# A change to a kernel

A Trainium2 kernel in raw Bass for eight cores. Each change is traced through the code before it is run; then its result is given, and at the end why.

## The inputs

From the reference program:

~~~python
kernel_name = 'mk_adaln_d2_jaxref_r8_2eeb36'
~~~

The reference program's inputs, by name, type and shape, before any split over the cores:

~~~text
L0_attn_x: float32 [16, 512, 128]
L0_attn_Wq: float32 [128, 512]
L0_attn_Wk: float32 [128, 512]
L0_attn_Wv: float32 [128, 512]
L0_attn_Wout: float32 [512, 128]
L0_attn_bout: float32 [128]
L0_ffn_w_gate: float32 [128, 8]
L0_ffn_w_expert: float32 [128, 128]
L0_ffn_b_expert: float32 [128]
L0_c: float32 [16, 128]
L0_wmod: float32 [128, 768]
L1_attn_Wq: float32 [128, 128]
L1_attn_Wk: float32 [128, 128]
L1_attn_Wv: float32 [128, 128]
L1_attn_bias_table: float32 [255, 16]
L1_attn_ln_gamma: float32 [128]
L1_attn_ln_beta: float32 [128]
L1_ffn_w_router: float32 [128, 8]
L1_ffn_w_gating: float32 [128, 8]
L1_ffn_w_gate: float32 [8, 128, 512]
L1_ffn_w_up: float32 [8, 128, 512]
L1_ffn_w_down: float32 [8, 512, 128]
L1_c: float32 [16, 128]
L1_wmod: float32 [128, 768]
~~~

## The kernel

This version passes the check below. Parts that the changes do not touch are left out, as marked.

~~~python
import numpy as np
import concourse.bass as bass
from concourse import mybir
from concourse.alu_op_type import AluOpType as ALU
from contextlib import ExitStack
F32 = mybir.dt.float32
F32R = mybir.dt.float32r
I32 = mybir.dt.int32
ACT = mybir.ActivationFunctionType
X = mybir.AxisListType.X
CORES = 8
BATCHES, S, D = 16, 512, 128
OWN = BATCHES // CORES
# ... lines 14 to 16 left out
P = 128
NC = S // P
# ... lines 19 to 29 left out
E1, FF = 8, 512
FC = FF // P
TEMP = 0.1
NH = 3
NU = 3
NF = E1 * FC
WARM = 11
LATE1 = ((), (0,), (1, 2), (3,), (4, 5), (6,), (7,), ())
def path_steps(total):
    first, last = total - OWN, total - 1
    steps, mixture = [], []
    def add(k, *s):
        steps.append((k, s))
# ... lines 43 to 65 left out
    def mix():
        if any(s[0] == "gu" for _, s in mixture):
            steps.append(mixture.pop(0))
            if mixture[0][1][0] == "down":
                steps.append(mixture.pop(0))
    for s in (("load",), ("init", 0), ("ln", 0), ("lnb", 0), ("init", 1), ("ht", 0), ("scb",),
              ("proj0", 0), ("v0", 0), ("v0", 1), ("gates",), ("xp",)):
# ... lines 73 to 78 left out
    for k in range(total):
        for p in range(PAIRS):
            maxima, turned = ahead(k, p)
            prev = (k, p - 1) if p else (k - 1, PAIRS - 1)
            for jc in range(NC):
# ... lines 84 to 97 left out
                if jc == 1 and 0 < PAIRS * k + p <= E1:
                    add(k, "expert", PAIRS * k + p - 1)
                if jc in (1, 2):
                    n = len(maxima) // 2
                    steps.extend(maxima[n * (jc - 1):n * jc])
                if jc == 3:
                    steps.append(turned)
# ... lines 105 to 109 left out
                if k < last:
# ... lines 111 to 116 left out
    for n, (k, g) in enumerate(groups):
        prev, nxt = groups[n - 1] if n else None, groups[n + 1] if n + 1 < len(groups) else None
        for jc in range(NC):
            for hp in range(2):
                add(k, "sc1", g, jc, hp)
                if n == jc == hp == 0:
                    add(last, "pv0", PAIRS - 1, NC - 1)
# ... lines 124 to 133 left out
                if n == 2 and not hp:
                    after0(last, (2, jc))
                if hp == 1:
                    if n == 0 and jc == 1:
                        add(last, "z0", PAIRS - 1)
                    if n == 0 and jc > 1:
                        add(last, ("zt", "rz0")[jc - 2], PAIRS - 1)
                    if n == 1:
                        after0(last, (1, jc))
                    if n == 2:
                        before1(last, (2, jc))
# ... lines 145 to 154 left out
                    if n == G + 1 and jc < 3:
                        add(first, *(("lnb", 4), ("ht", 3), ("route",))[jc])
                        if jc == 2:
                            mixture = mixture_steps(first)
                if k == last and g:
                    mix()
        if nxt:
            add(nxt[0], "mt1", nxt[1])
        if n + 2 < len(groups):
            add(groups[n + 2][0], "proj1", groups[n + 2][1])
# ... lines 165 to 180 stand in the diff
SIDE = {"gates", "mt0", "z0", "out0", "count", "full", "pos"}
def on_side(k, s, first):
    return s[0] in SIDE or (s[0] == "ht" and s[1] < 2) or (s[0] in ("mt1", "d1") and k == first)
class Batch:
    def __init__(self, path, k):
        self.path, self.k, self.col = path, k, path.cols[k]
        self.prefix, self.first, self.last = path.prefix(k), k == path.counted, k == len(path.cols) - 1
        self.par = k % 2
class Path:
    def __init__(self, cols):
        self.cols, self.counted, self.last = cols, len(cols) - OWN, len(cols) - 1
        self.steps = path_steps(len(cols))
        self.batches = [Batch(self, k) for k in range(len(cols))]
        self.slot, self.before, last, n = {}, {}, [None] * (NU + 1), 0
        for use in self.steps:
            if use[1][0] in UNITS:
                u = NU if on_side(*use, self.counted) else n % NU
                n += u < NU
                self.slot[use], self.before[use], last[u] = u, last[u], use
        self.last_aside = last[NU]
# ... lines 201 to 204 left out
JOINED = SHORT.steps.index((EARLY + 1, ("sc0", 0, 0)))
assert SHORT.steps[:JOINED] == LONG.steps[:JOINED] and (len(LONG.cols) - len(SHORT.cols)) % 6 % 3 == 0
class Signal:
    def __init__(self, sem, per, early, base=0):
        self.sem, self.per, self.early, self.base = sem, per, early, base
    def at(self, path, batch, n=0):
        assert -self.per <= n < self.per
        if n < 0:
            batch, n = batch - 1, n + self.per
        if batch < 0:
            return self.base
        has = self.early if path.prefix(batch) else self.per
        before = sum(self.early if path.prefix(k) else self.per for k in range(batch))
        return self.base + before + min(n + 1, has)
class Chain:
    def __init__(self, sem):
        self.sem, self.n = sem, 0
    def add(self):
        self.n += 1
        return 1
def build_program(nc, x, cT, wmod, wqkv0, wout0, bout0, wg0, we0, be0, wqk1, wv1T, table, t_last,
                  gamma, beta, wr1, wgu1, wd1, counted, out):
    ctx = ExitStack()
    with ctx:
        def sb(name, shape, dt=F32):
            return ctx.enter_context(nc.sbuf_tensor(name, shape, dt))
        def sem(name):
            return ctx.enter_context(nc.semaphore(name))
# ... lines 233 to 235 left out
        wo = sb("wo", [P, PAIRS, D])
        bo = sb("bo", [P, D])
        wg = sb("wg", [P, E0])
        we = sb("we", [P, D])
        be = sb("be", [P, D])
        w1 = sb("w1", [P, 2, 2, G, 3, QR], F32R)
        wv = sb("wv", [P, D])
        biasd = sb("biasd", [P, H1, 2 * P])
        tlast = sb("tlast", [P, H1])
        wr = sb("wr", [P, 2, E1])
        wgu = sb("wgu", [P, E1, 2, FF])
        wd = sb("wd", [P, E1, FC, D])
        wgate = sb("wgate", [P, 2, 2, D])
# ... lines 249 to 256 left out
        gam = sb("gam", [P, D])
        bet = sb("bet", [P, D])
        xin = sb("xin", [P, NC, D])
        gates = sb("gates", [P, 2, 4, D])
# ... lines 261 to 268 left out
        nrm = sb("nrm", [P, NC, D])
        h32 = sb("h32", [P, S])
        hT = sb("hT", [P, 2, S], F32R)
        xres = sb("xres", [P, 2, NC, D])
# ... lines 273 to 280 left out
        att = sb("att", [P, NC, D])
# ... lines 282 to 284 left out
        sm = sb("sm", [P, NC, 2, E1])
        sm2 = sb("sm2", [P, NC, 2, E1])
        sm3 = sb("sm3", [P, NC, E1])
        sc4 = sb("sc4", [P, 8, NC])
        cs = sb("cs", [P, NC, E0])
        oh = sb("oh", [P, NC, E0])
        ks = sb("ks", [P, S], F32R)
        rz1 = sb("rz1", [P, NC, HG])
        fT = sb("fT", [P, 2, S], F32R)
        cw = sb("cw", [P, 2, NC, E1])
# ... lines 295 to 300 stand in the diff
        X1 = [xs[:, i, :] for i in range(2)]
        K1 = [qk[:, i, :, :, :].rearrange("p a b n -> p (a b) n") for i in range(2)]
        OT = [oT[:, 0:2, :].rearrange("p a n -> p (a n)")[:, 0:S + 2 * P],
              oT[:, 2:4, :].rearrange("p a n -> p (a n)")[:, 0:S + 2 * P]]
        pairs_out = [hs[:, 0, :], hs[:, 1, :], oT[:, 2, :], oT[:, 3, :], oT[:, 0, :], oT[:, 1, :]]
        rz0 = th[:, 0, :]
        rzb = th[:, 1, :]
        zt = acc[:, :, :].rearrange("p c d -> p (c d)")
        scb = hs[:, 2, 0:2 * P].rearrange("p (l m) -> p l m", l=2)
        gbo = hs[:, 2, 2 * P:3 * P]
        gbe = hs[:, 2, 3 * P:4 * P]
        half = att
        vt = PS[:, 0, :].rearrange("p (c d) -> p c d", c=NC)
        gbeta = PS[:, 1, 0:D]
        tv = [PS[:, 1, (1 + i) * D:(2 + i) * D] for i in range(2)]
# ... lines 316 to 319 left out
        raw1 = xres[:, 1, 0:2, :]
# ... lines 321 to 323 left out
        t0 = xres[0:H1, 1, 2, 0:1]
# ... lines 325 to 327 left out
        side = ctx.enter_context(nc.psum_tensor("Y", [P, 1, S], F32))
        ring.append(side)
        Y = side[:, 0, :].rearrange("p (c d) -> p c d", c=NC)
# ... lines 331 to 374 left out
        gu_ps = signal("gu_ps", NF, 0)
        down_ps = signal("down_ps", NF, 0)
# ... lines 377 to 392 left out
        wshi_up = signal("wshi_up", 2 * E1, 0)
        th_up = signal("th_up", NF, 0)
# ... lines 395 to 411 left out
        xf_up = signal("xf_up", 1, 0)
        rt_up = signal("rt_up", 1, 0)
        cw_up = signal("cw_up", 1, 0)
        hs_up = signal("hs_up", NF, 0)
        gs_up = signal("gs_up", NF, 0)
# ... lines 417 to 422 stand in the diff
        dve_a = Chain(sem("vector_a"))
        scb_up = signal("scb_up", 1, 1)
        xp_up = signal("xp_up", 1, 1)
        rstd_up = {n: signal(f"rstd_up{n}", 1, int(n < 2)) for n in range(5)}
        ps0_up = signal("ps0_up", 3 * PAIRS, 3 * PAIRS)
# ... lines 428 to 433 left out
        ws_up = signal("ws_up", 2 * E1, 0)
# ... lines 435 to 437 left out
        def freed_by(s):
            k = s[0]
            if k == "gates":
# ... lines 441 to 483 left out
            return gs_up, s[1]
        def run(eng, parts, chains=()):
            def walk(path, steps):
                for k, step in steps:
                    if step[0] in parts:
                        parts[step[0]](path.batches[k], *step[1:])
            walk(SHORT, SHORT.steps[:JOINED])
            counts = [c.n for c in chains]
            eng.wait_ge(flag_up.sem, flag_up.at(SHORT, EARLY - 1))
            with eng.If(eng.value_load(flag[0:1, 0:1], min_val=0, max_val=1) < 1):
                walk(SHORT, SHORT.steps[JOINED:])
            with eng.Else():
                for c, n in zip(chains, counts):
                    c.n = n
                walk(LONG, LONG.steps[JOINED:])
        def unit(ph, *s):
            return ring[ph.path.slot[ph.k, s]]
        def products(ph, e):
            return O[:, :].rearrange("p (c d) -> p c d", c=NC) if e % 2 and (ph.last or e == E1 - 1) else Y
        def turn(ph, n):
            return (n if ph.first else NF + n) % NH
        def pieces(ph, n):
            if n == NF - 2:
                return [] if ph.last else [(ph.path.batches[ph.k + 1], 0)]
# ... lines 508 to 511 left out
        def normed(ph, n):
            return xin[:, :, :] if n == 0 else att[:, :, :] if n == 3 else xres[:, ph.par, :, :]
        block = ctx.enter_context(nc.Block())
        @block.sync
        def _(sp):
# ... lines 517 to 545 left out
            def expert(ph, e):
                sp.dma_start(wgu[:, e, :, :], wgu1[:, e, :, :]).then_inc(s_ffn, 16)
                sp.dma_start(wd[:, e, :, :], wd1[:, e, :, :]).then_inc(s_ffn, 16)
# ... lines 549 to 554 left out
            def down(ph, n):
                if n == NF - 1:
                    for i in range(2):
                        rows = slice(2 * i, 2 * i + 2)
                        sp.wait_ge(fout_up.sem, fout_up.at(ph.path, ph.k, i))
                        sp.dma_start(ov[ph.col - BEFORE][:, rows, :], acc[:, rows, :]).then_inc(stored.sem, 16)
# ... lines 561 to 563 left out
        def _(pool):
# ... lines 565 to 585 left out
            def scb_step(ph):
# ... lines 587 to 589 left out
                pool.tensor_copy(scb, sT[:, :, ph.col:ph.col + 1].broadcast_to([P, 2, P])).then_inc(scb_up.sem, 1)
            def xp(ph):
# ... lines 592 to 596 left out
                pool.tensor_tensor(gbo, gates[:, ph.par, 0, :], bo[:, :], ALU.mult).then_inc(pool_a.sem, pool_a.add())
                pool.wait_ge(pool_a.sem, pool_a.n)
                pool.tensor_tensor(xres[:, ph.par, :, :], xin[:, :, :], gbo.unsqueeze(1).broadcast_to([P, NC, D]),
                                   ALU.add).then_inc(xp_up.sem, 1)
            def ln(ph, n):
# ... lines 602 to 604 left out
                pool.tensor_tensor(shift[:, :], negmean[:, :], rstd[:, :], ALU.mult).then_inc(rstd_up[n].sem, 1)
# ... lines 606 to 616 left out
            def gate0(ph):
                if ph.first:
                    pool.wait_ge(s_small, 160)
                pool.tensor_tensor(gbe, gates[:, ph.par, 1, :], be[:, :], ALU.mult).then_inc(pool_a.sem, pool_a.add())
                pool.wait_ge(pool_a.sem, pool_a.n)
                pool.wait_ge(y0_up.sem, y0_up.at(ph.path, ph.k))
                pool.tensor_tensor(nrm[:, :, :], nrm[:, :, :], gbe.unsqueeze(1).broadcast_to([P, NC, D]), ALU.add
                                   ).then_inc(yb_up.sem, 1)
            def v1(ph):
                t, last = ph.k, ph.path.last
                if ph.first:
                    pool.wait_ge(pv0_ps.sem, pv0_ps.at(ph.path, last, NC * PAIRS - 1))
                    pool.memset(V1[:, :, :, DH1:DH1 + 1], 1.0).then_inc(s_ones, 1)
                    pool.wait_ge(z0_ps.sem, z0_ps.at(ph.path, last, PAIRS - 1))
# ... lines 631 to 633 left out
                pool.tensor_tensor(vt.rearrange("p c (h m) -> p c h m", h=H1), V1[:, :, :, 0:DH1],
                                   tlast[:, :].unsqueeze(1).unsqueeze(3).broadcast_to([P, NC, H1, DH1]),
                                   ALU.mult).then_inc(vt_up.sem, 1)
            def tv_step(ph):
                t, gate = ph.k, gates[:, ph.par, 2, :]
                pool.tensor_tensor(gbeta, gate, bet[:, :], ALU.mult).then_inc(pool_a.sem, pool_a.add())
                pool.wait_ge(pool_a.sem, pool_a.n)
                pool.tensor_tensor(gate, gate, gam[:, :], ALU.mult).then_inc(g1_up.sem, 1)
                pool.wait_ge(nrm_up[2].sem, nrm_up[2].at(ph.path, t))
                pool.tensor_tensor(xres[:, ph.par, :, :], xres[:, ph.par, :, :],
                                   gbeta.unsqueeze(1).broadcast_to([P, NC, D]), ALU.add
                                   ).then_inc(xb_up.sem, 1)
            def proj1(ph, g):
                t = ph.k
                pool.wait_ge(lo1_up.sem, lo1_up.at(ph.path, t, 2 * g + 1))
                pool.wait_ge(s_rows, 3)
                for h in range(HG):
                    pool.tensor_scalar(K1[g % 2][:, h, :], as32(ks[:, :]), mask[:, h:h + 1], 1.0,
                                       ALU.mult, ALU.mult).then_inc(km_up.sem, 1)
# ... lines 653 to 658 stand in the diff
            pool.wait_ge(s_gconst, 22)
            run(pool, {"scb": scb_step, "xp": xp, "ln": ln,
                    "sum0": sum0, "gate0": gate0, "v1": v1,
                       "tv": tv_step, "proj1": proj1, "post1": post1, "gu": gu},
                [pool_a])
        @block.scalar
        def _(act):
            ID, EXP, TANH, COPY = ACT.Identity, ACT.Exp, ACT.Tanh, ACT.Copy
            act.wait_ge(s_c, 16)
            act.activation(cth, craw, TANH, scale=0.5).then_inc(s_th, 1)
            def init(ph, n):
                if n == 0:
                    act.wait_ge(s_const, 1)
                    act.activation(onesr[:, :], ones[:, :], COPY).then_inc(s_ones0, 1)
                if n == 1:
                    act.wait_ge(s_wq, 16)
                    for q in w0_parts:
                        act.activation(w0[:, 0, q], raw0[:, q], COPY).then_inc(s_whi, 1)
            def ht(ph, l):
                t, u, col = ph.k, unit(ph, "ht", l), ph.col
# ... lines 679 to 682 left out
                if l != 1:
                    to = hT if l < 3 else fTs[1 - ph.first]
                    act.activation(to[:, 0, :], u[:, 0, :], ID, bias=b, scale=c).then_inc(hhi_up[l].sem, 1)
                act.activation(h32[:, :], u[:, 0, :], ID, bias=b, scale=c).then_inc(h32_up[l].sem, 1)
            def lnb(ph, n):
                src = normed(ph, n)
                act.wait_ge(rstd_up[n].sem, rstd_up[n].at(ph.path, ph.k))
                for c in range(NC):
                    i = act.activation(nrm[:, c, :], src[:, c, :], ID, bias=shift[:, c:c + 1], scale=rstd[:, c:c + 1])
# ... lines 692 to 694 left out
            def v0(ph, i):
                act.wait_ge(v0_ps.sem, v0_ps.at(ph.path, ph.k, i))
                act.wait_ge(pv0_ps.sem, pv0_ps.at(ph.path, ph.k, -1))
                act.activation(V[:, 2 * i:2 * i + 2, :], unit(ph, "v0", i)[:, :, :], COPY).then_inc(v0_up.sem, 1)
            def proj0(ph, p):
                act.wait_ge(proj0_ps.sem, proj0_ps.at(ph.path, ph.k, p))
                act.activation(qk[:, p % 2, 0, :, :], unit(ph, "proj0", p)[:, :, :], COPY).then_inc(hi0_up.sem, 1)
            def mt0(ph, p):
                act.wait_ge(mt0_ps.sem, mt0_ps.at(ph.path, ph.k, p))
                act.activation(mrow[:, p % 2, :], unit(ph, "mt0", p)[:, 0, :], COPY).then_inc(m0_up.sem, 1)
            def sc0(ph, p, jc):
# ... lines 706 to 711 left out
                act.activation(Pt[:, jc, :, :], unit(ph, "sc0", p, jc)[:, :, :], EXP,
                               scale=SCALE0).then_inc(p0_up.sem, 1)
            def pv0(ph, p, jc):
# ... lines 715 to 720 left out
                act.activation(pairs_out[q % len(pairs_out)], O[:, :], COPY).then_inc(oc0_up.sem, 1)
            def z0(ph, p):
                act.wait_ge(z0_ps.sem, z0_ps.at(ph.path, ph.k, p))
                act.wait_ge(o0_up.sem, o0_up.at(ph.path, ph.k, p - 1))
                act.activation(rz0, unit(ph, "z0", p)[:, 0, :], COPY).then_inc(zc_up.sem, 1)
            def zt_step(ph, p):
                act.wait_ge(rz_up.sem, rz_up.at(ph.path, ph.k, p))
                act.activation(rzb.rearrange("p (b c) -> p b c", c=QR),
                               rzs[:, :].unsqueeze(2).broadcast_to([P, S // QR, QR]), COPY).then_inc(rzb_up.sem, 1)
# ... lines 730 to 732 left out
            def v1(ph):
                act.wait_ge(v1_ps.sem, v1_ps.at(ph.path, ph.k))
                if ph.first:
                    act.wait_ge(pv0_ps.sem, pv0_ps.at(ph.path, ph.path.last, NC * PAIRS - 1))
# ... lines 737 to 740 left out
                u = unit(ph, "v1")
                act.activation(V1[:, :, :, 0:DH1], u[:, 0, :].rearrange("p (c h m) -> p c h m", c=NC, h=H1),
                               COPY).then_inc(v1_up.sem, 1)
            def tv_step(ph):
                act.wait_ge(tv_ps.sem, tv_ps.at(ph.path, ph.k))
                act.activation(tv[1 - ph.first], unit(ph, "tv")[:, 0, 0:D], COPY).then_inc(tv_up.sem, 1)
            def proj1(ph, g):
                t = ph.k
                act.wait_ge(proj1_ps.sem, proj1_ps.at(ph.path, t, g))
                u = unit(ph, "proj1", g)
                act.activation(X1[g % 2][0:96, :], u[0:96, 0, :], COPY).then_inc(hi1_up.sem, 1)
                act.wait_ge(km_up.sem, km_up.at(ph.path, t, HG * g - 1))
                act.activation(ks[0:96, :], u[0:96, 1, :], COPY).then_inc(hi1_up.sem, 1)
            def mt1(ph, g):
                act.wait_ge(mt1_ps.sem, mt1_ps.at(ph.path, ph.k, g))
                act.activation(X1[g % 2][96:100, :], unit(ph, "mt1", g)[0:4, 0, :], COPY).then_inc(m1_up.sem, 1)
            def sc1(ph, g, jc, hp):
# ... lines 758 to 761 left out
                else:
                    act.wait_ge(pv0_ps.sem, pv0_ps.at(ph.path, ph.path.last, NC * (PAIRS - 1) + n))
                    act.wait_ge(ps0_up.sem, ps0_up.at(ph.path, ph.path.last, 3 * PAIRS - 1))
                act.activation(Pt[:, n % 4, :, :], unit(ph, "sc1", g, jc, hp)[:, :, :], EXP,
                               scale=SCALE1).then_inc(p1_up.sem, 1)
            def d1(ph, g):
# ... lines 768 to 771 left out
                act.activation(OT[g % 2][:, 0:S], O[:, :], COPY).then_inc(ot1_up.sem, 1)
                act.wait_ge(d1_ps.sem, d1_ps.at(ph.path, t, g))
                act.activation(OT[g % 2][:, S:S + 2 * P], unit(ph, "d1", g)[:, 0, 2 * P - 1::-1], COPY).then_inc(ot1_up.sem, 1)
            def weights(ph, m):
                if m == 0:
                    act.wait_ge(s_ffn, 32 * E1)
                hi_parts(ph, m)
            def route(ph):
                act.wait_ge(rt_up.sem, rt_up.at(ph.path, ph.k))
                act.activation(sm2[:, :, 0, :], sm[:, :, 0, :], EXP).then_inc(er_up.sem, 1)
                act.activation(sm2[:, :, 1, :], sm[:, :, 1, :], EXP, scale=1.0 / TEMP).then_inc(er_up.sem, 1)
# ... lines 783 to 788 stand in the diff
                if n >= 2 or not ph.first:
                    act.wait_ge(hs_up.sem, hs_up.at(ph.path, f, n - 2))
                act.activation(th[:, n % 2, :], unit(ph, "gu", n)[:, 0, :], TANH, scale=0.5).then_inc(th_up.sem, 1)
                for b, m in pieces(ph, n):
                    hi_parts(b, m)
            def hi_parts(ph, m):
# ... lines 795 to 799 left out
                act.activation(ws[:, i, 0, :, :], wgu[:, e, :, q * 256:(q + 1) * 256], COPY
                               ).then_inc(wshi_up.sem, 1)
            run(act, {"init": init, "weights": weights, "lnb": lnb, "norm1": norm1, "ht": ht, "v0": v0, "proj0": proj0, "mt0": mt0, "sc0": sc0,
                    "pv0": pv0, "z0": z0, "zt": zt_step, "gate0": gate0, "v1": v1,
                      "tv": tv_step, "proj1": proj1, "mt1": mt1, "sc1": sc1, "d1": d1, "route": route, "gu": gu})
        @block.vector
        def _(dve):
            dve.memset(ones[:, :], 1.0).then_inc(s_const, 1)
            dve.memset(as32(xs[96:128, :, :]), 0.0).then_inc(s_rows, 1)
            def init(ph, n):
                if n == 0:
                    dve.wait_ge(s_th, 1)
                    dve.scalar_tensor_tensor(cth, cth, 1.0, craw, ALU.add, ALU.mult).then_inc(s_silu, 1)
                    dve.wait_ge(s_silu, 1)
                    dve.tensor_scalar(sT[:, :, :], cth, 0.5, None, ALU.mult).then_inc(s_silu, 1)
# ... lines 815 to 825 left out
                if n == 3:
                    dve.wait_ge(s_w1, 16)
                    for k in range(2):
                        r = (raw1[:, k, :].rearrange("p (g m) -> p g m", g=G).unsqueeze(2)
                             .broadcast_to([P, G, 3, QR]))
# ... lines 831 to 840 left out
            def gates_step(ph):
                t, n = ph.k, 1 if ph.prefix else 4
                dve.wait_ge(gates_ps.sem, gates_ps.at(ph.path, t))
                gp = unit(ph, "gates")[:, 0, 0:n * D].rearrange("p (k d) -> p k d", k=n)
                g, hv = gates[:, ph.par, 0:n, :], half[:, 0:n, :]
                dve.tensor_scalar(hv, gp, 0.0, 0.5, ALU.is_ge, ALU.subtract).then_inc(A.sem, A.add())
                dve.wait_ge(A.sem, A.n)
                dve.scalar_tensor_tensor(g, hv, 4.0, gp, ALU.mult, ALU.mult).then_inc(A.sem, A.add())
                dve.wait_ge(A.sem, A.n)
                dve.scalar_tensor_tensor(g, g, 0.5, hv, ALU.max, ALU.mult).then_inc(gates_up.sem, 1)
            def ln(ph, n):
# ... lines 852 to 862 left out
                dve.tensor_scalar(negmean[:, :], mv[:, :, 0], -1.0, None, ALU.mult)
# ... lines 864 to 870 left out
            def proj0(ph, p):
                i = p % 2
                dve.wait_ge(hi0_up.sem, hi0_up.at(ph.path, ph.k, p))
                dve.tensor_tensor(qk[:, i, 1, :, :], unit(ph, "proj0", p)[:, :, :], as32(qk[:, i, 0, :, :]),
                                  ALU.subtract).then_inc(lo0_up.sem, 1)
            def max0(ph, p, k):
                t = ph.k
                dve.wait_ge(max0_ps.sem, max0_ps.at(ph.path, t, 4 * p + k))
                dve.tensor_reduce(nm0[:, k, 0:65:64], unit(ph, "max0", p, k)[:, :, :], X,
# ... lines 880 to 887 left out
            def rz0_step(ph, p):
# ... lines 889 to 893 left out
                dve.tensor_tensor(o, o, rz0, ALU.mult).then_inc(o0_up.sem, 1)
            def wide(g):
                return g.unsqueeze(1).broadcast_to([P, NC, D])
            def out0(ph):
                t, xr = ph.k, xres[:, ph.par, :, :]
# ... lines 899 to 901 left out
                dve.tensor_tensor(nrm[:, :, :], y, wide(gates[:, ph.par, 0, :]), ALU.mult).then_inc(ga0_up.sem, 1)
                dve.wait_ge(ga0_up.sem, ga0_up.at(ph.path, t))
                dve.wait_ge(xp_up.sem, xp_up.at(ph.path, t))
                dve.tensor_tensor(xr, xr, nrm[:, :, :], ALU.add).then_inc(A.sem, A.add())
# ... lines 906 to 908 left out
            def gate0(ph):
# ... lines 910 to 920 left out
                dve.tensor_tensor(nrm[:, :, :], y, wide(gates[:, ph.par, 1, :]), ALU.mult).then_inc(y0_up.sem, 1)
# ... lines 922 to 925 left out
            def choose(lg, t):
# ... lines 927 to 930 left out
                dve.scalar_tensor_tensor(sm3[:, :, :], sm[:, :, 0, :], 0.0,
                                         rev[:, :].unsqueeze(1).broadcast_to([P, NC, E0]),
                                         ALU.is_equal, ALU.mult).then_inc(A.sem, A.add())
# ... lines 934 to 938 left out
            def count(ph):
# ... lines 940 to 947 left out
                dve.scalar_tensor_tensor(cs[:, 0, :], cs[:, 1, :], valid[:, ph.col:ph.col + 1], cs[:, 0, :],
                                         ALU.mult, ALU.add).then_inc(counts_up.sem, 1)
            def full(ph):
                dve.wait_ge(full_ps.sem, full_ps.at(ph.path, ph.k))
                dve.tensor_reduce(sc4[:, 0, 0:1], unit(ph, "full")[:, 0, 0:E0], X, ALU.min).then_inc(A.sem, A.add())
                dve.wait_ge(A.sem, A.n)
                dve.scalar_tensor_tensor(flag[:, :], sc4[:, 0, 0:1], float(CAP), valid[:, EARLY:EARLY + 1],
                                         ALU.is_lt, ALU.mult).then_inc(flag_up.sem, 1)
            def pos(ph):
                t, xr = ph.k, xres[:, ph.par, :, :]
                dve.wait_ge(pos_ps.sem, pos_ps.at(ph.path, t))
                ps = unit(ph, "pos")[:, 0, 0:NC * E0].rearrange("p (c e) -> p c e", c=NC)
                dve.scalar_tensor_tensor(sm3[:, :, :], ps, float(CAP), oh[:, :, :], ALU.is_le, ALU.mult
# ... lines 961 to 965 left out
                dve.tensor_tensor(sc4[:, 5, :], sc4[:, 4, :], sc4[:, 3, :], ALU.mult).then_inc(A.sem, A.add())
                dve.wait_ge(A.sem, A.n)
                dve.wait_ge(yb_up.sem, yb_up.at(ph.path, t))
                for c in range(NC):
                    i = dve.scalar_tensor_tensor(xr[:, c, :], nrm[:, c, :], sc4[:, 5, c:c + 1], xr[:, c, :],
                                                 ALU.mult, ALU.add)
                i.then_inc(A.sem, A.add())
                dve.wait_ge(A.sem, A.n)
            def proj1(ph, g):
                t = ph.k
                u = unit(ph, "proj1", g)
# ... lines 977 to 982 left out
            def max1(ph, g, k):
# ... lines 984 to 986 left out
                dve.tensor_reduce(nm1[:, g % 2, 2 * half:2 * half + 2, h], unit(ph, "max1", g, k)[:, :, :], X,
                                  ALU.max, negate=True).then_inc(max1_up.sem, 1)
            def nat(ph, g):
                t = ph.k
                dve.wait_ge(nat_ps.sem, nat_ps.at(ph.path, t, g))
                u = unit(ph, "nat", g)
# ... lines 993 to 997 left out
                dve.tensor_tensor(a, o[:, :, :, 0:DH1],
                                  rz1[:, :, :].unsqueeze(3).broadcast_to([P, NC, HG, DH1]), ALU.mult).then_inc(A.sem, A.add())
                dve.wait_ge(A.sem, A.n)
                dve.tensor_tensor(a[:, 0:2], a[:, 0:2], d[:, :, :, 0:DH1], ALU.add).then_inc(att_up.sem, 1)
            def post1(ph):
                dve.wait_ge(tv_up.sem, tv_up.at(ph.path, ph.k))
                dve.wait_ge(att_up.sem, att_up.at(ph.path, ph.k, G - 1))
                dve.tensor_tensor(att[:, :, :], att[:, :, :], wide(tv[1 - ph.first]), ALU.add).then_inc(A.sem, A.add())
                dve.wait_ge(A.sem, A.n)
                ln(ph, 3)
            def gain1(ph):
                t, xr = ph.k, xres[:, ph.par, :, :]
                dve.wait_ge(nrm_up[3].sem, nrm_up[3].at(ph.path, t))
                dve.wait_ge(g1_up.sem, g1_up.at(ph.path, t))
                dve.tensor_tensor(nrm[:, :, :], nrm[:, :, :], wide(gates[:, ph.par, 2, :]), ALU.mult
# ... lines 1013 to 1015 left out
                dve.tensor_tensor(xr, nrm[:, :, :], xr, ALU.add).then_inc(xf_up.sem, 1)
                dve.wait_ge(xf_up.sem, xf_up.at(ph.path, t))
            def route(ph):
                t = ph.k
                dve.wait_ge(route_ps.sem, route_ps.at(ph.path, t))
                lg = unit(ph, "route")[:, 0, 0:NC * 2 * E1].rearrange("p (c k e) -> p (c k) e", c=NC, k=2)
# ... lines 1022 to 1024 left out
                dve.tensor_tensor(d, lg, sc4[:, 0:2, :].rearrange("p a c -> p (a c)").unsqueeze(2)
                                  .broadcast_to([P, 2 * NC, E1]), ALU.subtract).then_inc(rt_up.sem, 1)
# ... lines 1027 to 1029 left out
                dve.tensor_tensor(sm3[:, :, :], sm2[:, :, 0, :], sm2[:, :, 1, :], ALU.mult).then_inc(A.sem, A.add())
# ... lines 1031 to 1034 left out
                dve.tensor_tensor(sc4[:, 4, :], s2v[:, :, 0], s2v[:, :, 1], ALU.mult).then_inc(A.sem, A.add())
                dve.wait_ge(A.sem, A.n)
                dve.tensor_tensor(sm3[:, :, :], sm3[:, :, :], w8(sc4[:, 4, :]), ALU.mult).then_inc(A.sem, A.add())
# ... lines 1038 to 1044 left out
                dve.tensor_tensor(cw[:, ph.par, :, :], sm3[:, :, :], w8(sc4[:, 6, :]), ALU.mult).then_inc(cw_up.sem, 1)
            def lo_parts(ph, m):
                f = ph.k
                e, q, i = m // 4, (m // 2) % 2, (m // 2) % 2
                dve.wait_ge(wshi_up.sem, wshi_up.at(ph.path, f, m // 2))
                dve.tensor_tensor(ws[:, i, 1, :, :], wgu[:, e, :, q * 256:(q + 1) * 256],
                                   as32(ws[:, i, 0, :, :]), ALU.subtract).then_inc(ws_up.sem, 1)
            def gu(ph, n):
                f = ph.k
# ... lines 1054 to 1067 stand in the diff
                    for c in range(NC):
                        i = dve.tensor_scalar(acc[:, c, :], ys[:, c, :], w[:, c, e:e + 1], None, ALU.mult)
# ... lines 1070 to 1081 stand in the diff
                    dve.wait_ge(A.sem, A.n)
                    dve.tensor_tensor(acc[:, :, :], acc[:, :, :], xr, ALU.add).then_inc(A.sem, A.add())
                    return
                for c in range(NC):
                    i = dve.scalar_tensor_tensor(vt[:, c, :], ys[:, c, :], w[:, c, e:e + 1], gates[:, ph.par, 3, :],
                                                 ALU.mult, ALU.mult)
                    if c % 2:
                        half_out, done = slice(c - 1, c + 1), (last_up if c < NC - 1 else acc_up)
# ... lines 1090 to 1092 left out
                        dve.tensor_tensor(acc[:, half_out, :], acc[:, half_out, :], vt[:, half_out, :], ALU.add
                                          ).then_inc(fout_up.sem, 1)
            run(dve, {"init": init, "gates": gates_step, "ln": ln, "gain1": gain1, "ht": ht, "proj0": proj0,
                    "max0": max0, "zt": zt_step, "rz0": rz0_step,
                      "out0": out0, "gate0": gate0, "count": count, "full": full, "pos": pos, "proj1": proj1,
                      "max1": max1, "nat": nat, "weights": lo_parts, "post1": post1, "route": route, "gu": gu, "down": down}, [dve_a])
        @block.tensor
        def _(pe):
            def mm(o, lhsT, rhs, start=True, stop=True, **k):
                return pe.matmul(o, lhsT, rhs, start=start, stop=stop, **k)
            pe.wait_ge(s_const, 1)
            for _ in range(WARM):
                mm(O[:, 0:P], ones[:, :], ones[:, :])
# ... lines 1106 to 1108 left out
            for k in range(8):
                i = mm(mp[:, k, :], rawm[:, k, :], sT[:, k // 4, :])
# ... lines 1111 to 1121 left out
            def split3(o, w_hi, w_lo, m_hi, m_lo):
                mm(o, w_hi, m_hi, stop=False)
                mm(o, w_lo, m_hi, start=False, stop=False)
                return mm(o, w_hi, m_lo, start=False)
            def gates_step(ph):
                u = claim(ph, "gates")
# ... lines 1128 to 1130 left out
                if ph.prefix:
                    i = mm(u[:, 0, 0:D], scb[:, 0, :], wgate[:, 0, 0, :])
                else:
                    for l in range(2):
                        i = mm(u[:, 0, 256 * l:256 * l + 256], scb[:, l, :],
# ... lines 1136 to 1155 left out
            def proj0(ph, p):
# ... lines 1157 to 1162 left out
                for k in range(2):
                    mm(u[:, k, :], w0[:, 0, cols[k]], hT[:, 0, :], stop=False)
                    mm(u[:, k, :], w0[:, 1, cols[k]], hT[:, 0, :], start=False, stop=False)
                pe.wait_ge(hlo_up[0].sem, hlo_up[0].at(ph.path, t))
                for k in range(2):
                    i = mm(u[:, k, :], w0[:, 0, cols[k]], hT[:, 1, :], start=False)
# ... lines 1169 to 1217 left out
            def out0(ph):
# ... lines 1219 to 1222 left out
                for p in range(PAIRS):
                    o = pairs_out[(PAIRS * t + p) % len(pairs_out)]
                    pe.wait_ge(o0_up.sem, o0_up.at(ph.path, t, p))
                    for c in range(NC):
                        i = mm(u[:, 0, c * P:(c + 1) * P], o[:, c * P:(c + 1) * P], wo[:, p, :],
                               start=p == 0 and c == 0, stop=p == PAIRS - 1 and c == NC - 1,
                               skip_group_check=True)
# ... lines 1230 to 1246 left out
            def full(ph):
                u = claim(ph, "full")
                pe.wait_ge(counts_up.sem, counts_up.at(ph.path, ph.k))
                mm(u[:, 0, 0:E0], ones[:, :], cs[:, 0, :]).then_inc(full_ps.sem, 1)
# ... lines 1251 to 1257 left out
            def v1(ph):
                u = claim(ph, "v1")
                pe.wait_ge(h32_up[2].sem, h32_up[2].at(ph.path, ph.k))
                for c in range(NC):
                    i = mm(u[:, 0, c * P:(c + 1) * P], h32[:, c * P:(c + 1) * P], wv[:, :])
                i.then_inc(v1_ps.sem, 1)
            def tv_step(ph):
                u = claim(ph, "tv")
                pe.wait_ge(vt_up.sem, vt_up.at(ph.path, ph.k))
                for c in range(NC):
                    i = mm(u[:, 0, 0:D], ones[:, :], vt[:, c, :], start=c == 0, stop=c == NC - 1)
# ... lines 1269 to 1280 left out
            def max1(ph, g, k):
# ... lines 1282 to 1286 left out
                for j in range(2):
                    c = 2 * half + j
                    i = mm(u[:, j, :], X1[b][0:96, c * P:(c + 1) * P], K1[b][0:96, h, :])
# ... lines 1290 to 1296 left out
            def sc1(ph, g, jc, hp):
# ... lines 1298 to 1300 left out
                for i2 in range(2):
                    i = mm(u[:, i2, :], K1[b][:, 2 * hp + i2, jc * P:(jc + 1) * P], X1[b][:, :])
                i.then_inc(sc1_ps.sem, 1)
            def pv1(ph, g, jc):
# ... lines 1305 to 1311 left out
                elif jc == 0:
                    pe.wait_ge(oc0_up.sem, oc0_up.at(ph.path, ph.path.last, PAIRS - 1))
                for h in range(HG):
                    i = mm(O[QR * h:QR * h + QR, :], V1[:, jc, HG * g + h, :], Pt[:, (n + h // 2) % 4, h % 2, :],
                           start=jc == 0, stop=jc == NC - 1)
                i.then_inc(pv1_ps.sem, 1)
            def d1(ph, g):
# ... lines 1319 to 1322 left out
                for h in range(HG):
                    hh = HG * g + h
                    r = slice(QR * h, QR * h + QR)
                    mm(u[r, 0, 0:2 * P], V1[:, 3, hh, :], biasd[:, hh, :], stop=False)
                    i = mm(u[r, 0, P:2 * P], V1[:, 2, hh, :], biasd[:, hh, 0:P], start=False)
# ... lines 1328 to 1336 left out
            def route(ph):
                u = claim(ph, "route")
                pe.wait_ge(h32_up[3].sem, h32_up[3].at(ph.path, ph.k))
                for c in range(NC):
                    i = mm(u[:, 0, 16 * c:16 * c + 16], h32[:, c * P:(c + 1) * P],
                           wr[:, :, :].rearrange("p k e -> p (k e)"))
                i.then_inc(route_ps.sem, 1)
            def gu(ph, n):
                f = ph.k
                u, to = claim(ph, "gu", n), fTs[1 - ph.first]
                if n == 0:
                    pe.wait_ge(hlo_up[3].sem, hlo_up[3].at(ph.path, f))
                i2, c0 = (n // 2) % 2, 128 * (n % 2)
                pe.wait_ge(ws_up.sem, ws_up.at(ph.path, f, n // 2))
                for k in range(2):
                    i = split3(u[:, k, :], ws[:, i2, 0, k, c0:c0 + P], ws[:, i2, 1, k, c0:c0 + P],
                               to[:, 0, :], to[:, 1, :])
                i.then_inc(gu_ps.sem, 1)
            def down(ph, n):
                f, e, fc = ph.k, n // FC, n % FC
                pe.wait_ge(hs_up.sem, hs_up.at(ph.path, f, n))
                if n == 0 and ph.first:
                    k, prev = ph.path.last_aside
                    sig, m = freed_by(prev)
                    pe.wait_ge(sig.sem, sig.at(ph.path, k, m))
                if fc == 0 and ph.first and e == E1 - 1:
# ... lines 1363 to 1371 stand in the diff
                     "pos": pos, "v1": v1, "tv": tv_step, "proj1": proj1, "max1": max1, "mt1": mt1, "sc1": sc1, "pv1": pv1,
                     "d1": d1, "nat": nat, "route": route, "gu": gu, "down": down})
def kernel(L0_attn_x, L0_attn_Wq, L0_attn_Wk, L0_attn_Wv, L0_attn_Wout, L0_attn_bout, L0_ffn_w_gate,
           L0_ffn_w_expert, L0_ffn_b_expert, L0_c, L0_wmod, L1_attn_Wq, L1_attn_Wk, L1_attn_Wv,
           L1_attn_bias_table, L1_attn_ln_gamma, L1_attn_ln_beta, L1_ffn_w_router, L1_ffn_w_gating,
           L1_ffn_w_gate, L1_ffn_w_up, L1_ffn_w_down, L1_c, L1_wmod):
# ... lines 1378 to 1381 left out
    wmod = np.stack([np.asarray(L0_wmod).reshape(D, 6, D), np.asarray(L1_wmod).reshape(D, 6, D)], axis=1)
# ... lines 1383 to 1385 left out
    shared = {
# ... lines 1387 to 1401 left out
        "wd1": a(np.asarray(L1_ffn_w_down).reshape(E1, FC, P, D).transpose(2, 0, 1, 3)),
# ... lines 1403 to 1412 left out
    out = nc.dram_tensor("out", (OWN, S, D), F32, kind="ExternalOutput").ap()
# ... lines 1414 to 1416 left out
~~~

## The check

Each version is built for the chip and then run in the instruction-level simulator with its race detector on. The run must end, and the outputs must be finite and agree with the reference within bounds. A version can fail by a data race, a semaphore race, a deadlock, NaN or inf, wrong values, a read of memory that it has not written, or a refusal by the build. The simulator fills memory that was never written with NaN and refuses most reads of bytes that still belong to an earlier tile. The race detector takes semaphore waits and drains, with what follows from them, as order. Queue order serves between TensorE's matmuls and transposes, except in the row-tile case below; on another engine it does not order a compute instruction's write after an earlier compute instruction's read, whatever the distance. It also counts as data races, when nothing orders them, two engines on one PSUM bank and 32-partition quadrant, reads included; two matmuls from different row tiles of one tiling mode into one bank and quadrant; and two Pool instructions in which different Q7 cores both read or both write the same 16 partitions, the cores being counted from each operand's start partition. A wait on an engine's compute instruction covers its earlier compute instructions. Most reads of SBUF or PSUM bytes last written under another tensor's name are refused, padding included.

## Change 1, to the kernel above

~~~diff
--- before.py
+++ after.py
@@ -165,16 +165,19 @@
     for s in (("pv1", G - 1, NC - 1), ("d1", G - 1), ("nat", G - 1), ("post1",), ("norm1",), ("gain1",), ("ln", 4), ("lnb", 4), ("ht", 3), ("route",)):
         add(last, *s)
         mix()
-    rest, then = mixture[-2:], mixture_steps(last)
+    rest, then = mixture[-2:], mixture_steps(last, True)
     steps += mixture[:-2] + [then[0], rest[0], then[1], rest[1]] + then[2:]
     return steps
-def mixture_steps(k):
+def mixture_steps(k, ends=False):
     steps = []
     for n in range(NF + 2):
         if n < NF:
             steps.append((k, ("gu", n)))
         if n >= 2:
             steps.append((k, ("down", n - 2)))
+    if ends:
+        i = steps.index((k, ("gu", NF - 1)))
+        steps[i - 1:i + 1] = steps[i], steps[i - 1]
     return steps
 UNITS = {"gates", "ht", "v0", "proj0", "max0", "mt0", "sc0", "z0", "out0", "gate0", "pos", "v1", "tv",
          "proj1", "max1", "mt1", "sc1", "d1", "nat", "route", "gu", "count", "full"}
@@ -295,6 +298,7 @@
         hs = sb("hs", [P, NH, S])
         th = sb("th", [P, 2, S])
         acc = sb("acc", [P, NC, D])
+        wdg = sb("wdg", [P, 2, FC, D])
         ws = (w0[:, :, :].rearrange("p a n -> p (a n)")[:, 0:4 * FF]
               .rearrange("p (a b k m) -> p a b k m", a=2, b=2, k=2))
         V1 = V[:, :, :].rearrange("p c (h m) -> p c h m", h=H1)
@@ -417,6 +421,10 @@
         acc_up = signal("acc_up", E1, 0)
         fout_up = signal("fout_up", 2, 0)
         last_up = signal("last_up", 1, 0)
+        half_ps = sem("half_of_last_product")
+        s_copied = sem("last_up_units_copied")
+        s_fold = sem("gate_in_last_experts")
+        s_gated = sem("others_gated")
         full_ps = signal("full_ps", 1, 0, 1)
         flag_up = signal("flag_up", 1, 0, 1)
         counts_up = signal("counts_up", 1, 1)
@@ -653,6 +661,8 @@
             def post1(ph):
                 ln(ph, 3)
             def gu(ph, n):
+                if ph.last and n == NF - 1:
+                    return
                 pool.wait_ge(gs_up.sem, gs_up.at(ph.path, ph.k, n))
                 pool.tensor_tensor(hs[:, turn(ph, n), :], hs[:, turn(ph, n), :], th[:, n % 2, :], ALU.mult
                                    ).then_inc(hs_up.sem, 1)
@@ -783,6 +793,13 @@
             def gu(ph, n):
                 f = ph.k
                 act.wait_ge(gu_ps.sem, gu_ps.at(ph.path, f, n))
+                if ph.last and n == NF - 1:
+                    act.wait_ge(hs_up.sem, hs_up.at(ph.path, f, n - 2))
+                    act.activation(th[:, n % 2, :], unit(ph, "gu", n)[:, 0, :], TANH, scale=0.5).then_inc(th_up.sem, 1)
+                    act.wait_ge(down_ps.sem, down_ps.at(ph.path, f, n - NH))
+                    act.activation(hs[:, turn(ph, n), :], unit(ph, "gu", n)[:, 1, :], COPY, scale=0.5
+                                   ).then_inc(s_copied, 1)
+                    return
                 if n >= NH or not ph.first:
                     act.wait_ge(down_ps.sem, down_ps.at(ph.path, f, n - NH))
                 act.activation(hs[:, turn(ph, n), :], unit(ph, "gu", n)[:, 1, :], COPY, scale=0.5)
@@ -1054,14 +1071,44 @@
                 dve.wait_ge(th_up.sem, th_up.at(ph.path, f, n))
                 dve.scalar_tensor_tensor(th[:, n % 2, :], th[:, n % 2, :], 1.0, unit(ph, "gu", n)[:, 0, :],
                                          ALU.add, ALU.mult).then_inc(gs_up.sem, 1)
+                if ph.last and n == NF - 1:
+                    dve.wait_ge(gs_up.sem, gs_up.at(ph.path, f, n))
+                    dve.wait_ge(s_copied, 1)
+                    dve.tensor_tensor(hs[:, turn(ph, n), :], hs[:, turn(ph, n), :], th[:, n % 2, :], ALU.mult
+                                      ).then_inc(hs_up.sem, 1)
                 for b, m in pieces(ph, n):
                     lo_parts(b, m)
+            def gate_last(ph, n):
+                xr, gate = xres[:, ph.par, :, :], gates[:, ph.par, 3, :]
+                for i in range(2):
+                    if n == 5 + 4 * i:
+                        dve.tensor_tensor(wdg[:, i, :, :], wd[:, E1 - 2 + i, :, :],
+                                          gate.unsqueeze(1).broadcast_to([P, FC, D]), ALU.mult).then_inc(s_fold, 1)
+                if n == FC * (E1 - 2) + 1:
+                    dve.wait_ge(acc_up.sem, acc_up.at(ph.path, ph.k, E1 - 3))
+                    dve.tensor_tensor(acc[:, :, :], acc[:, :, :], wide(gate), ALU.mult).then_inc(A.sem, A.add())
+                    dve.wait_ge(A.sem, A.n)
+                    dve.tensor_tensor(acc[:, :, :], acc[:, :, :], xr, ALU.add).then_inc(s_gated, 1)
             def down(ph, n):
                 f, e = ph.k, n // FC
+                if ph.last:
+                    gate_last(ph, n)
                 if n % FC != FC - 1:
                     return
+                xr, ys, w = xres[:, ph.par, :, :], products(ph, e), cw[:, ph.par, :, :]
+                if ph.last and e == E1 - 1:
+                    dve.wait_ge(acc_up.sem, acc_up.at(ph.path, f, e - 1))
+                    for c in range(NC):
+                        if c == 0:
+                            dve.wait_ge(half_ps, 1)
+                        if c == 2:
+                            dve.wait_ge(down_ps.sem, down_ps.at(ph.path, f, n))
+                        i = dve.scalar_tensor_tensor(acc[:, c, :], ys[:, c, :], w[:, c, e:e + 1], acc[:, c, :],
+                                                     ALU.mult, ALU.add)
+                        if c % 2:
+                            i.then_inc(fout_up.sem, 1)
+                    return
                 dve.wait_ge(down_ps.sem, down_ps.at(ph.path, f, n))
-                xr, ys, w = xres[:, ph.par, :, :], products(ph, e), cw[:, ph.par, :, :]
                 if e == 0:
                     dve.wait_ge(cw_up.sem, cw_up.at(ph.path, f))
                     dve.wait_ge(stored.sem, stored.at(ph.path, f, -1))
@@ -1070,12 +1117,14 @@
                     i.then_inc(acc_up.sem, 1)
                     return
                 dve.wait_ge(acc_up.sem, acc_up.at(ph.path, f, e - 1))
+                if ph.last and e == E1 - 2:
+                    dve.wait_ge(s_gated, 1)
                 if e < E1 - 1:
                     for c in range(NC):
                         i = dve.scalar_tensor_tensor(acc[:, c, :], ys[:, c, :], w[:, c, e:e + 1], acc[:, c, :],
                                                      ALU.mult, ALU.add)
                     i.then_inc(acc_up.sem, 1)
-                    if e < E1 - 2:
+                    if ph.last or e < E1 - 2:
                         return
                     dve.wait_ge(acc_up.sem, acc_up.at(ph.path, f, e))
                     dve.tensor_tensor(acc[:, :, :], acc[:, :, :], wide(gates[:, ph.par, 3, :]), ALU.mult).then_inc(A.sem, A.add())
@@ -1363,9 +1412,15 @@
                     pe.wait_ge(ot1_up.sem, ot1_up.at(ph.path, ph.path.last, 2 * G - 2))
                 elif fc == 0:
                     pe.wait_ge(acc_up.sem, acc_up.at(ph.path, f, e - 2 if ph.last else e - 1))
+                w = wd[:, e, fc, :]
+                if ph.last and e >= E1 - 2:
+                    pe.wait_ge(s_fold, e - E1 + 3)
+                    w = wdg[:, e - E1 + 2, fc, :]
                 for c in range(NC):
-                    i = mm(products(ph, e)[:, c, :], hs[:, turn(ph, n), c * P:(c + 1) * P], wd[:, e, fc, :],
+                    i = mm(products(ph, e)[:, c, :], hs[:, turn(ph, n), c * P:(c + 1) * P], w,
                            start=fc == 0 and c == 0, stop=fc == FC - 1 and c == NC - 1, skip_group_check=True)
+                    if ph.last and n == NF - 1 and c == 1:
+                        i.then_inc(half_ps, 1)
                 i.then_inc(down_ps.sem, 1)
             run(pe, {"gates": gates_step, "ht": ht, "v0": v0, "proj0": proj0, "max0": max0, "mt0": mt0,
                      "sc0": sc0, "pv0": pv0, "z0": z0, "out0": out0, "gate0": gate0, "count": count, "full": full,
~~~

### Trace

**Step 1. The hunks in order.**
- `mixture_steps(k, ends=False)`: for `last` only, `("gu", 31)` changes places with the step before it.
- `wdg = sb("wdg", [P, 2, FC, D])`: new SBUF, 2·4·128·4 = 4096 bytes per partition.
- Four new semaphores: `half_ps`, `s_copied`, `s_fold`, `s_gated`.
- Pool `gu`: skips n = 31 of the last batch.
- ACT `gu`: for n = 31, tanh goes before the copy, and the copy increments `s_copied`.
- DVE `gu`: does the Pool multiply for n = 31 and increments `hs_up`.
- DVE `gate_last`: fills `wdg` at n = 5 and 9, and gates `acc` and adds `xr` at n = 25.
- DVE `down`: for e = 7 of the last batch, accumulates straight into `acc`, starting on `half_ps`. For e = 6 it waits on `s_gated` and returns early.
- PE `down`: e = 6 and 7 of the last batch use `wdg`. Matmul c = 1 of n = 31 increments `half_ps`.

**Step 2. The swapped order.** NF = 32. The end of the plain list is gu30, down28, gu31, down29, down30, down31. With `ends` it is gu30, gu31, down28, down29, down30, down31. Could gu31 wait for something behind it? On PE, gu31 claims a unit slot. `down` is not in `UNITS`, so slots do not shift. With three slots the predecessor is gu28, freed by `gs_up` 28, which DVE gives in its gu28. PE then waits for `ws_up` at 15, the piece shared with gu30. Nothing there needs down28.
On ACT, gu31 waits for `hs_up` 29 (Pool, gu29), does the tanh, then waits for `down_ps` at 28. PE runs down28 right after its gu31. PE down28 needs `hs_up` 28, `s_fold` 2 and `acc_up` at 5, all produced by DVE or Pool steps ahead of gu31. DVE gu31 waits for `th_up` 31, its own `gs_up`, then `s_copied`, which follows from down28. DVE's down23, which gives `acc_up` 5, is earlier in its queue. There is no cycle.

**Step 3. The n = 31 operands.** ACT copies the second half of the unit into `hs[:, turn, :]` after `down_ps` 28, so the old hs slot has been read. ACT and DVE both read unit gu31. DVE's `scalar_tensor_tensor` on half 0 follows `th_up`. ACT's copy reads half 1, index `[:, 1, :]`, of a two-plane unit; PE writes `u[:, k, :]` with 512 fp32 columns, so each k is its own 2 KiB bank. DVE on half 0 and ACT on half 1 use different banks. The DVE multiply waits for its own `gs_up` and for `s_copied` 1, so both inputs are complete. That gives `hs_up` its 32nd increment of this batch in place of the Pool's. Increments by Pool for n ≤ 30 and by DVE for n = 31 share one semaphore: is the DVE one ordered behind Pool's for n = 30? DVE waits for `s_copied`, which follows ACT's wait on `down_ps` 28 and `hs_up` 29. Pool's increment for n = 30 is not covered by those.

**Step 4. That increment in detail.** Can DVE's n = 31 increment reach `hs_up` before Pool's n = 30? Pool n = 30 needs `gs_up` 30, given by DVE before gu31, and its multiply runs beside DVE's gu31. PE down30 waits for `hs_up` at 31 increments of this batch. If DVE's came first, that wait would be met by the wrong increment, with hs30 still incomplete. On ACT, tanh 31 uses `th[:, 1]` and waits only for hs 29. The copy waits for down28, and down28 needs only hs 28. So no wait printed puts Pool's multiply for n = 30 in front of DVE's increment. This is a possible semaphore race, though the unseen middle of DVE `gu` (around line 1054) could hold a wait that orders it. It remains open.

**Step 5. The folded weights.** `wdg[:, 0]` is written at n = 5 from `wd[:, 6]`, and `wdg[:, 1]` at n = 9 from `wd[:, 7]`. The wd loads are covered: ACT waits for `s_ffn` 256 = 32·8 before its first piece, and DVE follows through `wshi_up`. `gates[..., 3, :]` comes from DVE's own `gates_step`, ordered long before. PE waits for `s_fold` at 6−8+3 = 1 and 7−8+3 = 2, so each read follows its write. Both operands are SBUF fp32, from partition 0. Algebraically, gate multiplies the output column d, which is wd's last axis, so the fold is right.

**Step 6. The gating of `acc`.** At n = 25, DVE waits for `acc_up` of expert 5 (given at n = 23), multiplies, waits on A, adds `xr` and increments `s_gated`. Expert 6 (n = 27) waits for `s_gated` 1 and adds a product already gated. Expert 7 waits for `acc_up` of 6. The sum is xr + gate·Σ(0..5) + terms 6 and 7. `fout_up` is incremented at c = 1 and c = 3, as SP's two stores expect. Pages of c = 0 are covered by c = 1's completion.

**Step 7. The early read of the last product.** Which bank is it? `products(ph, 7)` has e % 2 = 1 and `ph.last`, so it is `O[:, :].rearrange("p (c d) -> p c d", c=NC)`. O carries 4·128 = 512 fp32 per partition, 2048 bytes, which is one PSUM bank.
PE at n = 31 issues c = 0, c = 1 with `i.then_inc(half_ps, 1)`, then c = 2 and c = 3, and only the last gets `down_ps`. DVE:
`if c == 0: dve.wait_ge(half_ps, 1)`
then reads `ys[:, 0, :]` and `ys[:, 1, :]`. `if c == 2: dve.wait_ge(down_ps.sem, ...)` comes only after those.
Thus DVE reads columns 0..255 of O while PE may be writing columns 256..511 of the same bank, on all four quadrants. Does another wait stop this? DVE's remaining wait, `acc_up` of expert 6, concerns DVE's own work. PE's c = 2 and c = 3 have no wait. The columns are disjoint, but the Trainium skill's PSUM page says any two engines on one bank and quadrant collide even at disjoint columns, and asks for guarding by bank. Nothing closes this.

**Step 8. Space.** `wdg` adds 4 KiB per partition. Several buffers sit in omitted lines, so no total can be formed.

**Step 9. Weighing.** The build and the dependency order look sound, and the values would be right. The PE writes of c = 2, 3 in O against the DVE reads of c = 0, 1 are unordered in every run, since DVE is released exactly between them. The `hs_up` order of step 4 is merely possible and depends on timing and unseen lines. The forecast is a PSUM bank conflict on O in the final product, reported as a data race.

Verdict before the run: it fails with a data race (chance of passing: 5 in 100).

### Result

The version failed with a semaphore race.

~~~text
SemaphoreRace: PE (I-13702) waits for semaphore $202 hs_up >= 63, which can be met by Pool (I-655) (incremented it to 63) and also by DVE (I-7145) (incremented it to 64): on hardware the wait may pass after either.
~~~

## Trying a fix

Step 4 left this fault open: with 32 increments from the first own batch, `down` 30's wait counts 63. Pool gives 63 and DVE 64, unordered. DVE must wait for 63 before its multiply, the only place where its increment can be held. Step 7's bank fault is mended too.

~~~diff
--- before.py
+++ after.py
@@ -509,4 +509,6 @@
         def products(ph, e):
             return O[:, :].rearrange("p (c d) -> p c d", c=NC) if e % 2 and (ph.last or e == E1 - 1) else Y
+        def product(ph, e, c):
+            return (Y if ph.last and e == E1 - 1 and c > 1 else products(ph, e))[:, c, :]
         def turn(ph, n):
             return (n if ph.first else NF + n) % NH
@@ -1075,4 +1077,5 @@
                     dve.wait_ge(gs_up.sem, gs_up.at(ph.path, f, n))
                     dve.wait_ge(s_copied, 1)
+                    dve.wait_ge(hs_up.sem, hs_up.at(ph.path, f, n - 1))
                     dve.tensor_tensor(hs[:, turn(ph, n), :], hs[:, turn(ph, n), :], th[:, n % 2, :], ALU.mult
                                       ).then_inc(hs_up.sem, 1)
@@ -1104,5 +1107,5 @@
                         if c == 2:
                             dve.wait_ge(down_ps.sem, down_ps.at(ph.path, f, n))
-                        i = dve.scalar_tensor_tensor(acc[:, c, :], ys[:, c, :], w[:, c, e:e + 1], acc[:, c, :],
+                        i = dve.scalar_tensor_tensor(acc[:, c, :], product(ph, e, c), w[:, c, e:e + 1], acc[:, c, :],
                                                      ALU.mult, ALU.add)
                         if c % 2:
@@ -1412,12 +1415,14 @@
                     pe.wait_ge(ot1_up.sem, ot1_up.at(ph.path, ph.path.last, 2 * G - 2))
                 elif fc == 0:
-                    pe.wait_ge(acc_up.sem, acc_up.at(ph.path, f, e - 2 if ph.last else e - 1))
+                    pe.wait_ge(acc_up.sem, acc_up.at(ph.path, f, e - 2 if ph.last and e < E1 - 1 else e - 1))
                 w = wd[:, e, fc, :]
                 if ph.last and e >= E1 - 2:
                     pe.wait_ge(s_fold, e - E1 + 3)
                     w = wdg[:, e - E1 + 2, fc, :]
+                split = ph.last and e == E1 - 1
                 for c in range(NC):
-                    i = mm(products(ph, e)[:, c, :], hs[:, turn(ph, n), c * P:(c + 1) * P], w,
-                           start=fc == 0 and c == 0, stop=fc == FC - 1 and c == NC - 1, skip_group_check=True)
+                    i = mm(product(ph, e, c), hs[:, turn(ph, n), c * P:(c + 1) * P], w,
+                           start=fc == 0 and (c == 0 or (split and c == 2)),
+                           stop=fc == FC - 1 and (c == NC - 1 or (split and c == 1)), skip_group_check=True)
                     if ph.last and n == NF - 1 and c == 1:
                         i.then_inc(half_ps, 1)
~~~

DVE's 64th increment now follows Pool's 63rd, which needs only `gs_up` 30 from an earlier DVE step. The last product's halves lie in `O` and `Y`, so the read behind `half_ps` shares no bank with later matmuls. `Y` is free after `acc_up` of expert 6, given in `down` 27 ahead of `gu` 31, so no cycle appears. Each bank gets its own `start`. No space is added. The remaining risk is in left-out lines. Chance of passing: 84 in 100.

The patched version passed the check.

The run shows that the patched version passes with both mends together; it was not run on a chip. The `hs_up` wait cures the reported race, at the price of holding DVE's product behind Pool's n = 30. The `O`/`Y` split was not tested alone; it gives up overlap, since PE's n = 28 now waits for expert 6. "the only place where its increment can be held" is false: ACT could wait before giving `s_copied`.

## Why change 1 failed

The deciding rule is in the message: a wait must not be satisfiable by either of two increments that nothing orders. In the passing kernel Pool made every `hs_up` increment, so its own sequence put n = 30 before n = 31. A chip could be harmed if DVE overtook Pool and PE then read `hs` of n = 30 too early: the engines run independently, as the Trainium skill's architecture overview says. That order was not run.

The trace in hindsight. Step 4 reached the cause, including the early n = 30 read, but left it "open", and step 9 called it "merely possible" and ranked it below the bank conflict. Step 4 also spoke of an unseen middle of DVE's `gu` around line 1054, but there is none: lines 1054 to 1067 stand in the diff and directly follow `f = ph.k`, so every wait in front of DVE's increment in `gu` is printed. Step 9 made the race depend on timing, but the check faults a wait that either of two unordered increments can meet. Its statement that the dependency order looks sound is false for the same reason.

Step 7's fault is also sound by the code and the skill's PSUM page. No message reported it, so step 9's forecast that the check would report it as a data race is not shown by a run. The patched version does not have it: c >= 2 goes to `Y` with its own `start`, and PE waits for `acc_up` of expert 6 before reusing `Y`.

To carry over. When one increment of a counting semaphore moves to another engine, check that the moved increment is ordered after the old engine's previous increment, or after each wait that counts that previous one. If it is ordered after neither, such a wait is a race when either of the two increments can meet it, whichever engine happens to come first.
